# Splitting the pass-one low-part work of the cached product between VectorE and a TensorE subtraction evacuated by ScalarE

A Trainium2 kernel in raw Bass, reviewed for correctness before it was run.

## The reference

~~~python
import numpy as np
import jax
import jax.numpy as jnp
def _softmax(x, axis=-1):
    return jax.nn.softmax(x, axis=axis)
def _gelu(x):
    return jax.nn.gelu(x, approximate=True)
def _silu(x):
    return jax.nn.silu(x)
def _sigmoid(x):
    return jax.nn.sigmoid(x)
def _layernorm(x, axis=-1, eps=1e-05):
    m = jnp.mean(x, axis=axis, keepdims=True)
    v = jnp.var(x, axis=axis, keepdims=True)
    return (x - m) / jnp.sqrt(v + eps)
def _scatter_add(tgt, idx, src, axis=0):
    return tgt.at[idx].add(src)
def _segment_sum(src, seg, n):
    return jax.ops.segment_sum(src, seg, n)
kernel_name = 'mk_adj_preln_d1_adj_r2_1bcdfb'
def setup_inputs(seed: int=0):
    np.random.seed(seed)
    _w = jnp.asarray
    def _rec_inputs():
        import jax
        import jax.numpy as jnp
        _gk = jax.random.key(seed)
        x = 7.22e-05 + 1 * jax.random.normal(jax.random.fold_in(_gk, 1), (64, 128, 1024), jnp.float32)
        _a = jax.random.bernoulli(jax.random.fold_in(_gk, 2), 0.015625, (128, 128))
        _a = jnp.logical_or(_a, jnp.swapaxes(_a, -1, -2))
        _a = jnp.logical_or(_a, jnp.eye(128, dtype=bool))
        _af = _a.astype(jnp.float32)
        _af = _af * jax.random.uniform(jax.random.fold_in(_gk, 3), (128, 128), jnp.float32, 0.05, 0.27663)
        adj = _af
        return (x, adj)
    x, adj = _rec_inputs()
    def _L0_gnn_setup():
        import jax, jax.numpy as jnp
        import numpy as np
        N, B, T = (1024, 16, 128)
        key = jax.random.key(seed)
        k1, k2, k3, k4 = jax.random.split(key, 4)
        x = jax.random.normal(k1, (B, T, N), dtype=jnp.float32)
        weight = jax.random.normal(k2, (T, T), dtype=jnp.float32) * (1.0 / np.sqrt(T))
        bias = jax.random.normal(k3, (T,), dtype=jnp.float32) * 0.01
        u = jax.random.uniform(k4, (N * N, 2), dtype=jnp.float32, minval=1e-06, maxval=1.0 - 1e-06)
        gumbel = -jnp.log(-jnp.log(u))
        return {'x': x, 'weight': weight, 'bias': bias, 'gumbel': gumbel}
    _L0_gnn_all = _L0_gnn_setup()
    _L0_gnn_in = {k: v for k, v in _L0_gnn_all.items() if k in ('bias', 'gumbel')}
    del _L0_gnn_all
    return {'x': x, 'adj': adj, 'L0_gnn_bias': _L0_gnn_in['bias'], 'L0_gnn_gumbel': _L0_gnn_in['gumbel']}
def reference(x, adj, L0_gnn_bias, L0_gnn_gumbel):
    import jax
    import jax.numpy as jnp
    def _L0_gnn_ref(x, weight, bias, gumbel):
        import jax, jax.numpy as jnp
        import numpy as np
        N, B, T = (1024, 16, 128)
        xp = jnp.transpose(x, (2, 0, 1))
        n = xp.shape[0]
        xs = jax.lax.stop_gradient(xp)
        x_avg = xs.mean(axis=1)
        x_norm = x_avg / jnp.maximum(jnp.linalg.norm(x_avg, axis=-1, keepdims=True), 1e-12)
        sim = (x_norm @ x_norm.T + 1.0) * 0.5
        sim_flat = sim.reshape(-1)
        score0 = sim_flat + gumbel[:, 0]
        score1 = 1.0 - sim_flat + gumbel[:, 1]
        adj = (score0 > score1).astype(xp.dtype).reshape(n, n)
        adj_sym = jnp.clip(adj + adj.T, 0.0, 1.0)
        nmask = jnp.clip(adj_sym + jnp.eye(n, dtype=xp.dtype), 0.0, 1.0)
        common = nmask @ nmask.T
        max_common = common.max()
        valid = adj_sym * (common > 1.0).astype(xp.dtype) > 0
        struct = jnp.where(valid, common / max_common * common, 0.0)
        W = adj * struct
        deg = W.sum(axis=0)
        dinv = jnp.where(deg > 0, deg ** (-0.5), 0.0)
        Wn = dinv[:, None] * W * dinv[None, :]
        xw = jnp.einsum('nbt,to->nbo', xp, weight)
        out = jnp.einsum('sd,sbt->dbt', Wn, xw) + bias
        return jnp.transpose(out, (1, 2, 0))
    h = jnp.maximum(_layernorm(x, axis=-1), 0.0)
    x = x + _L0_gnn_ref(h, adj, L0_gnn_bias, L0_gnn_gumbel)
    return x
_drawn_inputs = setup_inputs
def setup_inputs(seed=0):
    import zlib
    import numpy as np
    out = dict(_drawn_inputs(seed))
    spreads = {}
    factors = {'L0_gnn_bias': 6.086, 'L0_gnn_gumbel': 8.0}
    for name, (base, spread) in spreads.items():
        noise = np.random.default_rng([zlib.crc32(name.encode()), seed]).standard_normal(out[name].shape)
        drawn = base * np.exp(spread * noise) if base else spread * noise
        out[name] = jnp.asarray(drawn.astype(out[name].dtype))
    for name, factor in factors.items():
        out[name] = (out[name] * factor).astype(out[name].dtype)
    return out
~~~

## The kernel before

This version passed the check below.

Parts that the change does not touch are left out, as marked.

~~~python
from contextlib import ExitStack
import concourse.bass as bass
from concourse import mybir
def bass_preln_graph_layer(
    nc: bass.Bass,
    x: bass.AP,
    adj: bass.AP,
    bias: bass.AP,
    gumbel: bass.AP,
    out: bass.AP,
):
    fp32 = mybir.dt.float32
    fp16 = mybir.dt.float16
    bf16 = mybir.dt.bfloat16
    int32 = mybir.dt.int32
    ALU = mybir.AluOpType
    ACT = mybir.ActivationFunctionType
    AX = mybir.AxisListType
    B, T, N = x.shape
    P = 128
    NB = N // P
    HALF = 512
    GROUPS = B // 4
    STREAMED = 3
    G_RING = 6
    LN_EPS = 1e-5
    NORM_EPS = 1e-12
    W_TOP = 2.0 ** 9
    H_UP = 2.0 ** 10
    B_UP = 2.0 ** 12
    C_DOWN = 1.0 / 8
    A_ONE = C_DOWN ** 2
    TINY = 1e-18
    EXPONENT = 0x7F800000
    def entry(g, k):
        return g if k == STREAMED else GROUPS + STREAMED * g + k
    PIECES = [(i, 0, N) for i in range(NB - 1)] + [(NB - 1, 0, HALF), (NB - 1, HALF, N)]
    gumbel_block = gumbel.rearrange("(i p j) c -> i p (j c)", p=P, j=N)
    ctx = ExitStack()
    with ctx:
        def sb(name, shape, dt=fp32):
            return ctx.enter_context(nc.sbuf_tensor(name, shape, dt))
        def sem(name):
            return ctx.enter_context(nc.semaphore(name))
# ... lines 45 to 70 left out
        x_sq = xring[:, 6, :]
        diag_n = xring[:, 7, :]
        xw_uf = xw_u[:, :, :, :].rearrange("p k a n -> p (k a n)").bitcast(fp32)
        a_hi = adj_m
        a_lo = goutf.bitcast(fp16).rearrange("p (a n) -> p a n", n=N)
        h32_first = [xw_uf[:, N:2 * N], xw_uf[:, 2 * N:3 * N], rs_row[:, :]]
        h32_later = [region_a[:, k, :] for k in range(STREAMED)]
        h16 = [hring[:, k, :].bitcast(fp16).rearrange("p (a n) -> p a n", n=N) for k in range(STREAMED)]
        diag_c = gout[:, 1, 0:HALF].bitcast(bf16)
        diag_r = gout[:, 2, :]
        ones_b = gout[:, 3, 0:P // 2].bitcast(bf16)
        w_in = gout[:, 3, 0:P]
        w_t = gout[:, 3, P:2 * P]
        w_s = sb("w_s", [P, P])
        w16 = sb("w16", [P, 2, P], fp16)
        ones16 = sb("ones16", [P, 2], fp16)
        ident = sb("ident", [P, P])
        ident16 = sb("ident16", [P, P], fp16)
        ones = sb("ones", [P, P])
        bias_c = sb("bias_c", [P, 1])
        l1 = sb("l1", [P, 1])
        w_pow = sb("w_pow", [P, 1])
        w_up = sb("w_up", [P, 1])
        w_back = sb("w_back", [P, 1])
        stats = sb("stats", [P, 2, 4, 2, 6])
        mv = sb("mv", [P, 2, 4, 2])
        ve4 = sb("ve4", [P, 2, 4])
        sd = sb("sd", [P, 2, 4])
        y0 = sb("y0", [P, 2, 4])
        nt = sb("nt", [P, 2, 4])
        rstd = sb("rstd", [P, 2, 4])
        nmr = sb("nmr", [P, 2, 4])
        threes = sb("threes", [P, 4])
        zeros = sb("zeros", [P, 4])
        wait_pad = sb("wait_pad", [P, 1])
        col_v = sb("col_v", [P, NB])
        col_s = sb("col_s", [P, NB])
# ... lines 108 to 111 left out
        dinv_up = sb("dinv_up", [P, NB])
        dinv16 = sb("dinv16", [P, NB], fp16)
        s_col = sb("s_col", [P, NB])
        c_col = sb("c_col", [P, NB])
        r_col = sb("r_col", [P, NB])
        psum = ctx.enter_context(nc.psum_tensor("psum", [P, 8 * HALF], fp32))
        big = [psum[:, 0:N], psum[:, N:2 * N]]
        xwp = [psum[:, 2 * N:3 * N], psum[:, 3 * N:4 * N]]
        sum_ps = big[0]
        wt_ps = big[1][:, 0:P]
        ws_ps = big[1][:, HALF:HALF + P]
        norm_ps = big[1][:, 0:NB]
        deg_ps = xwp[0][:, 0:NB]
        s_ps = xwp[0][:, HALF:HALF + NB]
        c_ps = xwp[0]
        r_ps = xwp[0]
        sym_ps = big + xwp
        consts = sem("consts")
        w_loaded = sem("w_loaded")
        bias_loaded = sem("bias_loaded")
        w_turned = sem("w_turned")
        w_scaled = sem("w_scaled")
        w_back_turned = sem("w_back_turned")
        w_ready = sem("w_ready")
        x_loaded = [sem(f"x_loaded{s}") for s in range(16)]
        g_loaded = [sem(f"g_loaded{s}") for s in range(G_RING)]
        dve_step = sem("dve_step")
        pool_step = sem("pool_step")
        stats_made = sem("stats_made")
        mv_made = sem("mv_made")
        ve_made = sem("ve_made")
        sd_made = sem("sd_made")
        y0_made = sem("y0_made")
        rstd_made = sem("rstd_made")
        h_made = sem("h_made")
        h_used = sem("h_used")
        pool_added = sem("pool_added")
        xw_done = sem("xw_done")
        hi_made = sem("hi_made")
        lo_made = sem("lo_made")
        xsum_made = sem("xsum_made")
        sq_made = sem("sq_made")
        norm_done = sem("norm_done")
        normv_made = sem("normv_made")
        norms_made = sem("norms_made")
        diagn_made = sem("diagn_made")
        rnrow_done = sem("rnrow_done")
        xnrm_made = sem("xnrm_made")
        sim_done = sem("sim_done")
        simh_made = sem("simh_made")
        onem_made = sem("onem_made")
        score0_made = sem("score0_made")
        score1_made = sem("score1_made")
        adj_made = sem("adj_made")
        sym_done = sem("sym_done")
        nm_even = sem("nm_even")
        nm_odd = sem("nm_odd")
        common_done = sem("common_done")
# ... lines 170 to 207 left out
        block = ctx.enter_context(nc.Block())
        def cached_xw(g, part):
            at = (g * 2 + part) * N
            return cache[:, bass.ds(at, N)]
        @block.sync
        def _(sp):
# ... lines 214 to 251 left out
                    store(it * 2 + s // 4, s % 4)
                    load_x(s, it * 2 + (s // 4 + 2), s % 4)
            for s in range(8):
                store(GROUPS - 2 + s // 4, s % 4)
            for k in range(4):
                sp.wait_ge(out_stored[k], 16 * GROUPS)
        @block.gpsimd
        def _(pool):
            step = [0]
            def link(ins):
                step[0] += 1
                ins.then_inc(pool_step, 1)
                pool.wait_ge(pool_step, step[0])
            link(nc.gpsimd.memset(ident[:, :], 0.0))
            link(nc.gpsimd.affine_select(out=ident[:, :], in_=ident[:, :], compare_op=ALU.not_equal, fill=1.0,
                                         base=0, pattern=[[-1, P]], channel_multiplier=1))
            nc.gpsimd.tensor_copy(ident16[:, :], ident[:, :]).then_inc(consts, 1)
            link(nc.gpsimd.memset(ones16[:, :], 1.0))
            nc.gpsimd.memset(ones[:, :], 1.0).then_inc(consts, 1)
            link(nc.gpsimd.memset(threes[:, :], 3.0))
            link(nc.gpsimd.memset(zeros[:, :], 0.0))
            nc.gpsimd.memset(pool_sum, 0.0).then_inc(pool_added, 1)
            def newton(q, kk, y_ready, count, signal, base):
                pool.wait_ge(y_ready, count)
                y, v, t, r, m = y0[:, q, 0:kk], ve4[:, q, 0:kk], nt[:, q, 0:kk], rstd[:, q, 0:kk], nmr[:, q, 0:kk]
                nc.gpsimd.tensor_tensor(t, y, y, ALU.mult).then_inc(pool_step, 1)
                pool.wait_ge(pool_step, base + 1)
                nc.gpsimd.tensor_tensor(t, t, v, ALU.mult).then_inc(pool_step, 1)
                pool.wait_ge(pool_step, base + 2)
                nc.gpsimd.tensor_tensor(t, threes[:, 0:kk], t, ALU.subtract).then_inc(pool_step, 1)
                pool.wait_ge(pool_step, base + 3)
                nc.gpsimd.tensor_tensor(r, y, t, ALU.mult).then_inc(pool_step, 1)
                pool.wait_ge(pool_step, base + 4)
                nc.gpsimd.tensor_tensor(m, mv[:, q, 0:kk, 0], r, ALU.mult).then_inc(pool_step, 1)
                pool.wait_ge(pool_step, base + 5)
                nc.gpsimd.tensor_tensor(m, zeros[:, 0:kk], m, ALU.subtract).then_inc(signal, 1)
            base1 = step[0]
            def add(it, u, k):
                pool.wait_ge(h_made, it * 16 + (4 * u + k + 1))
                pool.wait_ge(pool_added, it * 8 + (2 * u + k + 1))
                nc.gpsimd.tensor_tensor(pool_sum, pool_sum, h1[(4 * u + k) % 8], ALU.add).then_inc(pool_added, 1)
            def pass1(it, first):
                for u in range(4):
                    newton(u % 2, 4, y0_made, it * 4 + (u + 1), rstd_made, it * 20 + (base1 + 5 * u))
                    if not (first and u == 0):
                        add(*((it, u - 1) if u else (it - 1, 3)), 1)
                    add(it, u, 0)
            pass1(0, True)
            with pool.Fori(1, GROUPS // 4) as it:
                pass1(it, False)
            add(GROUPS // 4 - 1, 3, 1)
            for i in range(NB):
                pool.wait_ge(onem_made, i + 1)
                pool.wait_ge(g_loaded[i % G_RING], 16 * (i // G_RING + 1))
                if i >= 2:
                    pool.wait_ge(adj_made, i - 1)
                nc.gpsimd.tensor_tensor(score1[i % 2], one_m[i % 2], gum[i % G_RING][:, 1:2 * N:2],
                                        ALU.add).then_inc(score1_made, 1)
            base2 = base1 + 5 * GROUPS
            newton(0, STREAMED, p_y0, 1, p_rstd, base2)
            for i in range(NB - 1):
                pool.wait_ge(ahi_made, i + 1)
                nc.gpsimd.tensor_tensor(a_lo[:, i, :], a_m[:, i, :], a_hi[:, i, :],
                                        ALU.subtract).then_inc(alo_pool, 1)
            pool.wait_ge(deg_done, 1)
            nc.gpsimd.memset(ones_b, 1.0).then_inc(onesb_made, 1)
            pool.wait_ge(rcol_made, 1)
            for j in range(NB):
                last = nc.gpsimd.tensor_tensor(diag_r[:, j * P:(j + 1) * P], ident[:, :],
                                               r_col[:, j:j + 1].to_broadcast([P, P]), ALU.mult)
            last.then_inc(diagr_made, 1)
            for i in range(0, NB, 2):
                pool.wait_ge(bhi_made, i + 1)
                nc.gpsimd.tensor_tensor(b_lo[:, i, :], a_m[:, i, :], b_hi[:, i, :],
                                        ALU.subtract).then_inc(blo_pool, 1)
            with pool.Fori(1, GROUPS) as g:
                newton(0, STREAMED, p_y0, g + 1, p_rstd, g * 5 + base2)
        @block.scalar
        def _(act):
            def normalise(x_tile, h_tile, q, k, signal):
                ins = nc.scalar.activation(h_tile, x_tile, ACT.Relu, bias=nmr[:, q, k:k + 1],
                                           scale=rstd[:, q, k:k + 1])
                if signal is not None:
                    ins.then_inc(signal, 1)
            def root(q, kk, signal):
                nc.scalar.activation(sd[:, q, 0:kk], ve4[:, q, 0:kk], ACT.Sqrt).then_inc(signal, 1)
            def hi_cached(g, u):
                act.wait_ge(xw_done, g + 1)
                nc.scalar.activation(cached_xw(g, 0), xwp[u], ACT.Copy).then_inc(hi_made, 1)
            act.wait_ge(ve_made, 1)
            root(0, 4, sd_made)
            def pass1(it, first, last):
                for u in range(4):
                    g = it * 4 + u
                    act.wait_ge(rstd_made, g + 1)
                    for k in range(4):
                        if not (first and u < 2):
                            if k < 2:
                                act.wait_ge(pool_added, g * 2 + (k - 2))
                            else:
                                act.wait_ge(h_used if k == 2 else xw_done, g * 2 - 3 if k == 2 else g - 1)
                        normalise(x1[4 * u + k], h1[(4 * u + k) % 8], u % 2, k, h_made)
                    if not (last and u == 3):
                        act.wait_ge(ve_made, g + 2)
                        root((u + 1) % 2, 4, sd_made)
                    if not (first and u == 0):
                        hi_cached(g - 1, (u + 1) % 2)
            pass1(0, True, False)
            with act.Fori(1, GROUPS // 4 - 1) as it:
                pass1(it, False, False)
            pass1(GROUPS // 4 - 1, False, True)
            act.wait_ge(xsum_made, 1)
            nc.scalar.activation(x_sq, x_sum, ACT.Square).then_inc(sq_made, 1)
            hi_cached(GROUPS - 1, 1)
            act.wait_ge(normv_made, 1)
            nc.scalar.activation(col_s[:, :], col_v[:, :], ACT.Sqrt).then_inc(norms_made, 1)
            for i in range(NB):
                act.wait_ge(sim_done, i + 1)
                if i >= 2:
                    act.wait_ge(score0_made, i - 1)
                nc.scalar.activation(sim_h[i % 2], big[i % 2], ACT.Copy, scale=0.5, bias=0.5).then_inc(simh_made, 1)
                act.wait_ge(simh_made, i + 1)
                if i >= 2:
                    act.wait_ge(score1_made, i - 1)
                nc.scalar.activation(one_m[i % 2], sim_h[i % 2], ACT.Copy, scale=-1.0, bias=1.0).then_inc(onem_made, 1)
            for i in range(0, NB, 2):
                act.wait_ge(sym_done, i + 1)
                nc.scalar.activation(nm_m[:, i, :], sym_ps[i % 4], ACT.Sign).then_inc(nm_even, 1)
            def normalise_streamed(x_tile, h32, k):
                normalise(x_tile, h32, 0, k, None)
                normalise(x_tile, h16[k][:, 0, :], 0, k, p_h)
            def high_a(p):
                i, c0, c1 = PIECES[p]
                act.wait_ge(a_made, p + 1)
                nc.scalar.activation(a_hi[:, i, c0:c1], a_m[:, i, c0:c1], ACT.Copy).then_inc(ahi_made, 1)
            for p, (i, c0, c1) in enumerate(PIECES):
                act.wait_ge(common_done, p + 1)
                nc.scalar.activation(a_m[:, i, c0:c1], big[i % 2][:, c0:c1], ACT.Square,
                                     scale=C_DOWN).then_inc(sq_common, 1)
# ... lines 391 to 393 left out
                if i == 0:
                    act.wait_ge(p_ve, 1)
                    root(0, STREAMED, p_sd)
                if i >= 1:
                    high_a(i - 1)
                    k = (i - 1) // 2
                    if i == 1:
                        act.wait_ge(p_rstd, 1)
                    if i % 2 == 1 and k < STREAMED:
                        normalise(x1[k], h32_first[k], 0, k, None)
                    elif k < STREAMED:
                        normalise(x1[k], h16[k][:, 0, :], 0, k, p_h)
            high_a(len(PIECES) - 1)
            def hi_streamed(n, k, src=xwp[1]):
                act.wait_ge(p_xw, n + 1)
                nc.scalar.activation(xw_u[:, k, 0, :], src, ACT.Copy, scale=1.0 / H_UP).then_inc(p_hi, 1)
            hi_streamed(0, 0)
            act.wait_ge(degv_made, 1)
            nc.scalar.activation(col_s[:, :], col_v[:, :], ACT.Sqrt).then_inc(degs_made, 1)
            hi_streamed(1, 1, big[0])
            for i in range(NB):
                act.wait_ge(b_made, i + 1)
                nc.scalar.activation(b_hi[:, i, :], a_m[:, i, :], ACT.Copy).then_inc(bhi_made, 1)
            hi_streamed(2, 2)
            act.wait_ge(rrow_done, 1)
            nc.scalar.activation(rs_row[:, :], r_ps, ACT.Copy).then_inc(rrow_made, 1)
            def pass2(it, us):
                for u in us:
                    g = it * 2 + u
                    act.wait_ge(p_ve, g + 2)
                    root(0, STREAMED, p_sd)
                    act.wait_ge(p_rstd, g + 2)
                    for k in range(STREAMED):
                        act.wait_ge(p_xw, g * 3 + (k + 1))
                        normalise_streamed(x1[4 * ((u + 1) % 2) + k], h32_later[k], k)
                    for k in range(STREAMED):
                        act.wait_ge(main_done, g * 4 + (k + 1))
                        hi_streamed(g * 3 + (k + 3), k)
            with act.Fori(0, GROUPS // 2 - 1) as it:
                pass2(it, (0, 1))
            pass2(GROUPS // 2 - 1, (0,))
        @block.vector
        def _(dve):
            step = [0]
            def link(ins):
                step[0] += 1
                ins.then_inc(dve_step, 1)
                dve.wait_ge(dve_step, step[0])
            def moments(x_tile, q, k, signal):
                nc.vector.bn_stats(stats[:, q, k, 0, :], x_tile[:, 0:HALF])
                nc.vector.bn_stats(stats[:, q, k, 1, :], x_tile[:, HALF:N]).then_inc(signal, 1)
            def variance(q, kk, up, stats_sem, n_stats, mv_sem, n_mv, ve_sem):
                dve.wait_ge(stats_sem, n_stats)
                nc.vector.memset(wait_pad[:, :], 0.0)
                for k in range(kk):
                    last = nc.vector.bn_aggr(mv[:, q, k, :], stats[:, q, k, :, :])
                last.then_inc(mv_sem, 1)
                dve.wait_ge(mv_sem, n_mv)
                nc.vector.tensor_scalar(ve4[:, q, 0:kk], mv[:, q, 0:kk, 1], LN_EPS, 4.0 / up ** 2, ALU.add,
                                        ALU.mult).then_inc(ve_sem, 1)
            def lo_cached(g, u):
                dve.wait_ge(hi_made, g + 1)
                nc.vector.tensor_tensor(cached_xw(g, 1), xwp[u], cached_xw(g, 0), ALU.subtract).then_inc(lo_made, 1)
            def tile_moments(it, u, k):
                dve.wait_ge(x_loaded[4 * u + k], it * 16 + 16)
                moments(x1[4 * u + k], u % 2, k, stats_made)
            for k in range(4):
                tile_moments(0, 0, k)
            variance(0, 4, 1.0, stats_made, 4, mv_made, 1, ve_made)
            dve.wait_ge(w_turned, 1)
            link(nc.vector.tensor_reduce(l1[:, :], wt_ps, AX.X, ALU.add, apply_absolute_value=True))
            link(nc.vector.tensor_scalar(l1[:, :], l1[:, :], 1e-30, None, ALU.max))
            link(nc.vector.tensor_scalar(w_pow[:, :].bitcast(int32), l1[:, :].bitcast(int32), EXPONENT, None,
                                         ALU.bitwise_and))
            link(nc.vector.reciprocal(w_up[:, :], w_pow[:, :]))
            link(nc.vector.tensor_scalar(w_up[:, :], w_up[:, :], W_TOP, None, ALU.mult))
            link(nc.vector.tensor_scalar(w_back[:, :], w_pow[:, :], 1.0 / W_TOP, None, ALU.mult))
            nc.vector.tensor_scalar(w_t, wt_ps, w_up[:, 0:1], None, ALU.mult).then_inc(w_scaled, 1)
            dve.wait_ge(w_back_turned, 1)
            link(nc.vector.tensor_copy(w_s[:, :], ws_ps))
            link(nc.vector.tensor_copy(w16[:, 0, :], w_s[:, :]))
            nc.vector.tensor_tensor(w16[:, 1, :], w_s[:, :], w16[:, 0, :], ALU.subtract).then_inc(w_ready, 1)
            def pass1(it, first, last):
                for u in range(4):
                    g = it * 4 + u
                    more = not (last and u == 3)
                    nxt = (it, u + 1) if u < 3 else (it + 1, 0)
                    if more:
                        tile_moments(*nxt, 0)
                    dve.wait_ge(sd_made, g + 1)
                    nc.vector.reciprocal(y0[:, u % 2, :], sd[:, u % 2, :]).then_inc(y0_made, 1)
                    if more:
                        for k in range(1, 4):
                            tile_moments(*nxt, k)
                    if not (first and u < 2):
                        lo_cached(g - 2, u % 2)
                    if more:
                        variance((u + 1) % 2, 4, 1.0, stats_made, g * 4 + 8, mv_made, g + 2, ve_made)
            pass1(0, True, False)
            with dve.Fori(1, GROUPS // 4 - 1) as it:
                pass1(it, False, False)
            pass1(GROUPS // 4 - 1, False, True)
            dve.wait_ge(h_used, 2 * GROUPS)
            dve.wait_ge(pool_added, 2 * GROUPS + 1)
            nc.vector.tensor_tensor(x_sum, sum_ps, pool_sum, ALU.add).then_inc(xsum_made, 1)
            def refine(v, y):
                link(nc.vector.tensor_tensor(col_t[:, :], y, y, ALU.mult))
                link(nc.vector.tensor_tensor(col_t[:, :], col_t[:, :], v, ALU.mult))
                link(nc.vector.tensor_scalar(col_t[:, :], col_t[:, :], -0.5, 1.5, ALU.mult, ALU.add))
                link(nc.vector.tensor_tensor(y, y, col_t[:, :], ALU.mult))
            dve.wait_ge(norm_done, 1)
            nc.vector.tensor_copy(col_v[:, :], norm_ps).then_inc(normv_made, 1)
            dve.wait_ge(norms_made, 1)
            link(nc.vector.tensor_scalar(col_y[:, :], col_s[:, :], TINY, None, ALU.max))
            link(nc.vector.reciprocal(rnorm[:, :], col_y[:, :]))
            dve.wait_ge(normv_made, 1)
            refine(col_v[:, :], rnorm[:, :])
            link(nc.vector.tensor_scalar(rnorm[:, :], rnorm[:, :], 1.0 / (B * NORM_EPS), None, ALU.min))
            for j in range(NB):
                last = nc.vector.tensor_scalar(diag_n[:, j * P:(j + 1) * P], ident[:, :], rnorm[:, j:j + 1], None,
                                               ALU.mult)
            last.then_inc(diagn_made, 1)
            lo_cached(GROUPS - 2, 0)
            lo_cached(GROUPS - 1, 1)
            dve.wait_ge(rnrow_done, 1)
            dve.wait_ge(xsum_made, 1)
# ... lines 520 to 544 left out
            def low_h(n, h32, k):
                dve.wait_ge(p_h, n + 1)
                nc.vector.tensor_tensor(h16[k][:, 1, :], h32, h16[k][:, 0, :], ALU.subtract).then_inc(p_hlo, 1)
            def low_a(p):
                i, c0, c1 = PIECES[p]
                dve.wait_ge(ahi_made, p + 1)
                nc.vector.tensor_tensor(a_lo[:, i, c0:c1], a_m[:, i, c0:c1], a_hi[:, i, c0:c1],
                                        ALU.subtract).then_inc(alo_dve, 1)
            for p, (i, c0, c1) in enumerate(PIECES):
                dve.wait_ge(sq_common, p + 1)
# ... lines 555 to 575 left out
            nc.vector.scalar_tensor_tensor(out=dinv[:, :], in0=col_v[:, :], scalar=0.0, in1=dinv[:, :],
                                           op0=ALU.is_gt, op1=ALU.mult).then_inc(dinv_made, 1)
            def lo_streamed(n, k, src=xwp[1]):
                dve.wait_ge(p_hi, n + 1)
                nc.vector.scalar_tensor_tensor(out=xw_u[:, k, 1, :], in0=src, scalar=1.0 / H_UP,
                                               in1=xw_u[:, k, 0, :], op0=ALU.mult, op1=ALU.subtract).then_inc(p_lo, 1)
            dve.wait_ge(dinv_made, 1)
            nc.vector.tensor_copy(dinv16[:, :], dinv[:, :]).then_inc(dinv16_made, 1)
# ... lines 584 to 606 left out
            for i in range(1, NB, 2):
                dve.wait_ge(bhi_made, i + 1)
                nc.vector.tensor_tensor(b_lo[:, i, :], a_m[:, i, :], b_hi[:, i, :],
                                        ALU.subtract).then_inc(blo_dve, 1)
            prepare(0, 0, 0)
            lo_streamed(2, 2)
            dve.wait_ge(bias_loaded, 16)
            dve.wait_ge(rrow_made, 1)
            def finish(it, s, first):
                g, k = it * 2 + s // 4, s % 4
                dve.wait_ge(main_done, g * 4 + (k + 1))
# ... lines 618 to 623 left out
                nc.vector.scalar_tensor_tensor(out=gout[:, k, :], in0=gout[:, k, :], scalar=bias_c[:, 0:1],
                                               in1=x1[s], op0=ALU.add, op1=ALU.add).then_inc(out_made, 1)
            def pass2(it, first, last):
                for u in range(2):
                    g = it * 2 + u
# ... lines 629 to 634 left out
                    for k in range(4):
                        finish(it, 4 * u + k, first)
                        if more and k == 0:
                            for kk in range(STREAMED):
                                low_h(g * 3 + (kk + 3), h32_later[kk], kk)
                        if more and k >= 1:
                            lo_streamed(g * 3 + (k + 2), k - 1)
            pass2(0, True, False)
            with dve.Fori(1, GROUPS // 2 - 1) as it:
                pass2(it, False, False)
            pass2(GROUPS // 2 - 1, False, True)
        @block.tensor
        def _(pe):
            pe.wait_ge(consts, 2)
            pe.wait_ge(w_loaded, 16)
            nc.tensor.transpose(wt_ps, w_in, ident[:, :]).then_inc(w_turned, 1)
            pe.wait_ge(w_scaled, 1)
            nc.tensor.transpose(ws_ps, w_t, ident[:, :]).then_inc(w_back_turned, 1)
            pe.wait_ge(w_ready, 1)
            def make_xw(dst, h_tile, signal):
                for j in range(NB):
                    mm = nc.tensor.matmul(dst[:, j * P:(j + 1) * P], h_tile[:, j * P:(j + 1) * P], w_s[:, :],
                                          start=True, stop=True)
                mm.then_inc(signal, 1)
            def pass1(it, first, last):
                for u in range(4):
                    g = it * 4 + u
                    for k in (2, 3):
                        h_tile = h1[(4 * u + k) % 8]
                        pe.wait_ge(h_made, g * 4 + (k + 1))
                        for c in range(0, N, HALF):
                            mm = nc.tensor.matmul(sum_ps[:, c:c + HALF], ident[:, :], h_tile[:, c:c + HALF],
                                                  start=(first and u == 0 and k == 2),
                                                  stop=(last and u == 3 and k == 3), skip_group_check=True)
                        mm.then_inc(h_used, 1)
                    if not (first and u < 2):
                        pe.wait_ge(lo_made, g - 1)
                    make_xw(xwp[u % 2], h_tile, xw_done)
            pass1(0, True, False)
            with pe.Fori(1, GROUPS // 4 - 1) as it:
                pass1(it, False, False)
            pass1(GROUPS // 4 - 1, False, True)
            def spread(dst, diag, ready, signal):
                pe.wait_ge(ready, 1)
                for j in range(NB):
                    mm = nc.tensor.matmul(dst[:, j * P:(j + 1) * P], ones[:, :], diag[:, j * P:(j + 1) * P],
                                          start=True, stop=True)
                mm.then_inc(signal, 1)
            pe.wait_ge(sq_made, 1)
            for j in range(NB):
                mm = nc.tensor.matmul(norm_ps[:, j:j + 1], x_sq[:, j * P:(j + 1) * P], ones[:, 0:1],
                                      start=True, stop=True)
            mm.then_inc(norm_done, 1)
            spread(big[1], diag_n, diagn_made, rnrow_done)
            pe.wait_ge(xnrm_made, 1)
            for i in range(NB):
                if i >= 2:
                    pe.wait_ge(simh_made, i - 1)
                for c in range(0, N, HALF):
                    mm = nc.tensor.matmul(big[i % 2][:, c:c + HALF], x_nrm[:, i * P:(i + 1) * P],
                                          x_nrm[:, c:c + HALF], start=True, stop=True)
                mm.then_inc(sim_done, 1)
            pe.wait_ge(adj_made, NB)
            pe.wait_ge(simh_made, NB)
            pe.wait_ge(lo_made, GROUPS)
            for i in range(NB):
                if i >= 4:
                    pe.wait_ge(nm_odd if i % 2 else nm_even, i // 2 - 1)
                dst = sym_ps[i % 4]
                for c in range(0, N, HALF):
                    nc.tensor.matmul(dst[:, c:c + HALF], ident16[:, :], adj_m[:, i, c:c + HALF],
                                     start=True, stop=False, skip_group_check=True)
                for j in range(NB):
                    nc.tensor.matmul(dst[:, j * P:(j + 1) * P], adj_m[:, j, i * P:(i + 1) * P], ident16[:, :],
                                     start=False, stop=False, skip_group_check=True)
                nc.tensor.matmul(dst[:, i * P:(i + 1) * P], ident16[:, :], ident16[:, :],
                                 start=False, stop=True, skip_group_check=True).then_inc(sym_done, 1)
            def degree(p):
                i, c0, c1 = PIECES[p]
                pe.wait_ge(alo_pool if i < NB - 1 else alo_dve, i + 1 if i < NB - 1 else p - (NB - 2))
                for part in (a_hi, a_lo):
                    for j in range(c0 // P, c1 // P):
                        mm = nc.tensor.matmul(deg_ps[:, j:j + 1], part[:, i, j * P:(j + 1) * P], ones16[:, 0:1],
                                              start=(i == 0 and j == 0 and part is a_hi),
                                              stop=(i == NB - 1 and part is a_lo), skip_group_check=True)
                return mm
            pe.wait_ge(nm_even, 3)
            for i, c0, c1 in PIECES:
                if i >= 2:
                    pe.wait_ge(sq_common, i - 1)
                for kb in range(NB):
                    if i == 0:
                        pe.wait_ge(nm_odd if kb % 2 else nm_even, kb // 2 + 1)
                    for c in range(c0, c1, HALF):
                        mm = nc.tensor.matmul(big[i % 2][:, c:c + HALF], nm_m[:, kb, i * P:(i + 1) * P],
                                              nm_m[:, kb, c:c + HALF], start=(kb == 0), stop=(kb == NB - 1))
                mm.then_inc(common_done, 1)
                if i >= 3 and c0 == 0:
                    degree(i - 3)
            def xw_streamed(n, k, n_out, dst=xwp[1]):
                pe.wait_ge(p_hlo, n + 1)
                if n_out is not None:
                    pe.wait_ge(p_lo, n_out)
                pairs = ((0, 0), (0, 1), (1, 0))
                for j in range(NB):
                    for a, b in pairs:
                        mm = nc.tensor.matmul(dst[:, j * P:(j + 1) * P], h16[k][:, a, j * P:(j + 1) * P],
                                              w16[:, b, :], start=((a, b) == pairs[0]), stop=((a, b) == pairs[-1]))
                mm.then_inc(p_xw, 1)
            degree(NB - 3)
            xw_streamed(0, 0, None)
# ... lines 746 to 751 left out
            for j in range(NB):
                for i in range(NB):
                    mm = nc.tensor.matmul(s_ps[:, j:j + 1], a_hi[:, i, j * P:(j + 1) * P], dinv16[:, i:i + 1],
                                          start=(i == 0), stop=(i == NB - 1))
            mm.then_inc(s_done, 1)
            pe.wait_ge(onesb_made, 1)
            for j in range(NB):
                pe.wait_ge(diagc_made, j + 1)
                mm = nc.tensor.matmul(c_ps[:, j * P:(j + 1) * P], ones_b, diag_c[:, j * P:(j + 1) * P],
                                      start=True, stop=True)
            mm.then_inc(crow_done, 1)
            xw_streamed(2, 2, 1)
            pe.wait_ge(p_lo, 2)
# ... lines 765 to 774 left out
            for k in (0, 1):
                for j in range(NB):
                    if k == 0:
                        pe.wait_ge(blo_dve if j % 2 else blo_pool, j // 2 + 1)
                    for c in range(0, N, HALF):
                        mm = nc.tensor.matmul(big[k][:, c:c + HALF], xw_u[:, k, 0, j * P:(j + 1) * P],
                                              b_lo[:, j, c:c + HALF], start=False, stop=(j == NB - 1))
                mm.then_inc(main_done, 1)
            def node_product(k, hi, lo):
                dst = big[k % 2]
                for j in range(NB):
                    for xw, parts in ((hi, (b_hi, b_lo)), (lo, (b_hi,))):
                        for part in parts:
                            for c in range(0, N, HALF):
                                mm = nc.tensor.matmul(dst[:, c:c + HALF], xw[:, j * P:(j + 1) * P],
                                                      part[:, j, c:c + HALF],
                                                      start=(j == 0 and xw is hi and part is b_hi),
                                                      stop=(j == NB - 1 and xw is lo))
                mm.then_inc(main_done, 1)
            def pass2(it, first, last):
                for u in range(2):
                    g = it * 2 + u
# ... lines 797 to 810 left out
_INS = ['x', 'adj', 'L0_gnn_bias', 'L0_gnn_gumbel']
_OUTS = [((64, 128, 1024), 'float32')]
def kernel(**inputs):
# ... lines 814 to 819 left out
    for name in _INS:
        a = _np.ascontiguousarray(inputs[name])
        arrays[f"in_{name}_dram"] = a
        args.append(nc.dram_tensor(f"in_{name}_dram", a.shape, _mybir.dt.from_np(a.dtype), kind="ExternalInput").ap())
    for i, (shape, dtype) in enumerate(_OUTS):
        dt = _mybir.dt.from_np(_np.dtype(dtype))
        args.append(nc.dram_tensor(f"out_{i}_dram", shape, dt, kind="ExternalOutput").ap())
# ... lines 827 to 831 left out
~~~

## The change

In pass one, each group's cached product `xw` is stored as a rounded high part plus a low remainder, and VectorE computed every remainder. The change moves the odd groups off VectorE. TensorE adds `minus16` (a negative identity) times the stored high part into the still resident PSUM product, and ScalarE copies the remainder into the cache. Even groups and the final group stay on VectorE, `lo_made` becomes `lo_dve` and `lo_act`, and the square root moves ahead of the last normalise so that VectorE and Pool start the next group sooner.

~~~diff
--- before.py
+++ after.py
@@ -85,8 +85,9 @@
         w16 = sb("w16", [P, 2, P], fp16)
         ones16 = sb("ones16", [P, 2], fp16)
         ident = sb("ident", [P, P])
         ident16 = sb("ident16", [P, P], fp16)
+        minus16 = sb("minus16", [P, P], fp16)
         ones = sb("ones", [P, P])
         bias_c = sb("bias_c", [P, 1])
         l1 = sb("l1", [P, 1])
         w_pow = sb("w_pow", [P, 1])
@@ -147,9 +148,11 @@
         h_used = sem("h_used")
         pool_added = sem("pool_added")
         xw_done = sem("xw_done")
         hi_made = sem("hi_made")
-        lo_made = sem("lo_made")
+        hi_taken = sem("hi_taken")
+        lo_dve = sem("lo_dve")
+        lo_act = sem("lo_act")
         xsum_made = sem("xsum_made")
         sq_made = sem("sq_made")
         norm_done = sem("norm_done")
         normv_made = sem("normv_made")
@@ -266,8 +269,11 @@
             link(nc.gpsimd.affine_select(out=ident[:, :], in_=ident[:, :], compare_op=ALU.not_equal, fill=1.0,
                                          base=0, pattern=[[-1, P]], channel_multiplier=1))
             nc.gpsimd.tensor_copy(ident16[:, :], ident[:, :]).then_inc(consts, 1)
             link(nc.gpsimd.memset(ones16[:, :], 1.0))
+            link(nc.gpsimd.memset(minus16[:, :], 0.0))
+            link(nc.gpsimd.affine_select(out=minus16[:, :], in_=minus16[:, :], compare_op=ALU.not_equal, fill=-1.0,
+                                         base=0, pattern=[[-1, P]], channel_multiplier=1))
             nc.gpsimd.memset(ones[:, :], 1.0).then_inc(consts, 1)
             link(nc.gpsimd.memset(threes[:, :], 3.0))
             link(nc.gpsimd.memset(zeros[:, :], 0.0))
             nc.gpsimd.memset(pool_sum, 0.0).then_inc(pool_added, 1)
@@ -337,8 +343,10 @@
                 nc.scalar.activation(sd[:, q, 0:kk], ve4[:, q, 0:kk], ACT.Sqrt).then_inc(signal, 1)
             def hi_cached(g, u):
                 act.wait_ge(xw_done, g + 1)
                 nc.scalar.activation(cached_xw(g, 0), xwp[u], ACT.Copy).then_inc(hi_made, 1)
+            def lo_odd(g):
+                nc.scalar.activation(cached_xw(g, 1), xwp[1], ACT.Copy).then_inc(lo_act, 1)
             act.wait_ge(ve_made, 1)
             root(0, 4, sd_made)
             def pass1(it, first, last):
                 for u in range(4):
@@ -349,12 +357,15 @@
                             if k < 2:
                                 act.wait_ge(pool_added, g * 2 + (k - 2))
                             else:
                                 act.wait_ge(h_used if k == 2 else xw_done, g * 2 - 3 if k == 2 else g - 1)
+                        if k == 3 and not (last and u == 3):
+                            act.wait_ge(ve_made, g + 2)
+                            root((u + 1) % 2, 4, sd_made)
+                        if k == 2 and u % 2 == 1 and not (first and u == 1):
+                            act.wait_ge(hi_taken, it * 2 + (u - 1) // 2)
+                            lo_odd(g - 2)
                         normalise(x1[4 * u + k], h1[(4 * u + k) % 8], u % 2, k, h_made)
-                    if not (last and u == 3):
-                        act.wait_ge(ve_made, g + 2)
-                        root((u + 1) % 2, 4, sd_made)
                     if not (first and u == 0):
                         hi_cached(g - 1, (u + 1) % 2)
             pass1(0, True, False)
             with act.Fori(1, GROUPS // 4 - 1) as it:
@@ -452,9 +463,9 @@
                 nc.vector.tensor_scalar(ve4[:, q, 0:kk], mv[:, q, 0:kk, 1], LN_EPS, 4.0 / up ** 2, ALU.add,
                                         ALU.mult).then_inc(ve_sem, 1)
             def lo_cached(g, u):
                 dve.wait_ge(hi_made, g + 1)
-                nc.vector.tensor_tensor(cached_xw(g, 1), xwp[u], cached_xw(g, 0), ALU.subtract).then_inc(lo_made, 1)
+                nc.vector.tensor_tensor(cached_xw(g, 1), xwp[u], cached_xw(g, 0), ALU.subtract).then_inc(lo_dve, 1)
             def tile_moments(it, u, k):
                 dve.wait_ge(x_loaded[4 * u + k], it * 16 + 16)
                 moments(x1[4 * u + k], u % 2, k, stats_made)
             for k in range(4):
@@ -484,10 +495,10 @@
                     nc.vector.reciprocal(y0[:, u % 2, :], sd[:, u % 2, :]).then_inc(y0_made, 1)
                     if more:
                         for k in range(1, 4):
                             tile_moments(*nxt, k)
-                    if not (first and u < 2):
-                        lo_cached(g - 2, u % 2)
+                    if u % 2 == 0 and not (first and u == 0):
+                        lo_cached(g - 2, 0)
                     if more:
                         variance((u + 1) % 2, 4, 1.0, stats_made, g * 4 + 8, mv_made, g + 2, ve_made)
             pass1(0, True, False)
             with dve.Fori(1, GROUPS // 4 - 1) as it:
@@ -667,10 +678,17 @@
                                                   start=(first and u == 0 and k == 2),
                                                   stop=(last and u == 3 and k == 3), skip_group_check=True)
                         mm.then_inc(h_used, 1)
                     if not (first and u < 2):
-                        pe.wait_ge(lo_made, g - 1)
+                        pe.wait_ge(lo_act if u % 2 else lo_dve, it * 2 + u // 2)
                     make_xw(xwp[u % 2], h_tile, xw_done)
+                    if u % 2 == 0 and not (first and u == 0):
+                        pe.wait_ge(hi_made, g)
+                        for c in range(0, N, HALF):
+                            mm = nc.tensor.matmul(xwp[1][:, c:c + HALF], minus16[:, :],
+                                                  cached_xw(g - 1, 0)[:, c:c + HALF],
+                                                  start=False, stop=True, skip_group_check=True)
+                        mm.then_inc(hi_taken, 1)
             pass1(0, True, False)
             with pe.Fori(1, GROUPS // 4 - 1) as it:
                 pass1(it, False, False)
             pass1(GROUPS // 4 - 1, False, True)
@@ -695,9 +713,9 @@
                                           x_nrm[:, c:c + HALF], start=True, stop=True)
                 mm.then_inc(sim_done, 1)
             pe.wait_ge(adj_made, NB)
             pe.wait_ge(simh_made, NB)
-            pe.wait_ge(lo_made, GROUPS)
+            pe.wait_ge(lo_dve, GROUPS // 2 + 1)
             for i in range(NB):
                 if i >= 4:
                     pe.wait_ge(nm_odd if i % 2 else nm_even, i // 2 - 1)
                 dst = sym_ps[i % 4]
~~~

## The check

The check is the build for the chip, then a run in the instruction-level simulator with its race detector on. The run must end, and the outputs must be finite and agree with the reference within bounds. The ways it can end:

A. it passes
B. a data race: two accesses to the same memory (SBUF, PSUM or DRAM) that nothing orders, a PSUM bank conflict among them
C. a semaphore race: a wait that different increments can meet, or an increment or clear that is not ordered with a wait and can change what the wait sees
D. deadlock or hang: instructions wait on each other for ever, whether the build finds the cycle, the simulator stops, or the run times out
E. NaN or inf turns up in an output or on the way
F. wrong values: finite, but they differ from the reference by more than the check allows
G. a read of memory that was never written or still holds another tile's data, or an access out of bounds
H. the build refuses the kernel: no space, an operand or instruction that the hardware rules do not allow, or a check of the builder such as low-precision accumulation
I. the chip stops the program with an error

## The review, before the run

**PSUM accumulation in `xwp[1]` (least trust).** The new matmul uses `start=False` over 512 columns, `xwp[1][:, c:c + HALF]`. It subtracts only where the written-bits are still set.

The product it should subtract from comes from `make_xw`. That function issues one matmul per 128-column slice, each with `start=True, stop=True`.

The Trainium skill's PSUM page says a starting matmul clears the bits of its whole 2 KiB bank on the quadrants it writes. It then sets bits only for its own columns. The data survives either way, so the old evacuate-only use was safe.

One bank holds four slices. After j=0..3 only columns 384–511 of the first bank have bits set, and after j=4..7 only columns 896–1023 of the second.

The `minus16` matmul therefore adds in those two slices. It overwrites columns 0–383 and 512–895 with `-hi`.

The old kernel shows that the simulator follows the whole-bank rule. `degree` starts only at `i == 0 and j == 0`, yet `deg_ps` columns 1–7 lie in a bank that the `sym_ps` matmuls had already written. If the clear covered only the written columns, that passing version would have added onto stale values. `skip_group_check=True` also takes away a check that might have objected.

**Size of the error.** ScalarE's `lo_odd` stores `lo = -hi` for node blocks 0–2 and 4–6 of odd groups 1 to 13. In `node_product`, `hi·b_hi + hi·b_lo + lo·b_hi` then collapses to `hi·b_lo`, which is nearly zero.

About three quarters of the aggregation vanishes in 7 of the 64 batch tiles. Mean `h` is about 0.4, an `adj` column sums to roughly 0.8, and `Wn` behaves roughly like an average. The lost term is about 0.2–0.3 beside an `x` of unit spread. Everything stays finite.

**Semaphore counts, GROUPS = 16, four trips.**
- `hi_taken`: one increment in trip 0 (u=2), then two per trip, 7 in all. ScalarE's `it * 2 + (u - 1) // 2` asks for 1, 2, …, 7, each supplied by the preceding even group. Safe.
- `lo_act`: 1 + 2·3 = 7. TensorE's `it * 2 + u // 2` at odd u asks for at most 7. Safe.
- `lo_dve`: 7 in the loop plus groups 14 and 15 afterwards makes 9, matching `GROUPS // 2 + 1`. Group 15 gets no `minus16` matmul and is subtracted by VectorE. Safe.
- Each new semaphore has one incrementing engine and is never cleared in the code shown.

**Ordering on `xwp[1]`.** ScalarE reads the high part after `xw_done`. TensorE writes after `pe.wait_ge(hi_made, g)`. ScalarE reads the remainder after `hi_taken`. The next `make_xw` waits for `lo_act`. No unordered pair and no bank conflict appears; `xwp[0]` sits in other banks and is guarded by `lo_dve`.

**Deadlock.** ScalarE at odd g waits for TensorE's work in group g-1. That needs `hi_made >= g-1`, given at the end of ScalarE's group g-1. The moved `root` waits for `ve_made >= g + 2`; VectorE's own waits on ScalarE on the path there are `sd_made >= g + 1` and `hi_made >= g - 1`, both already given. No cycle.

**Moved `root`.** `sd[:, (u + 1) % 2]` was last read by the reciprocal of group g-1. That is ordered by `rstd_made >= g + 1` through Pool and `y0_made`. Safe.

**Constants.** The `minus16` memset and select are both linked on `pool_step` before the `ones` memset that raises `consts` to 2, and TensorE waits for 2. `base1` is taken after them, so the Newton counts shift correctly.

**Build.** `minus16` costs 256 bytes per partition, and there are two more semaphores. The register-offset moving operand resembles the existing cached operands. The left-out lines could hide a tight SBUF budget, but nothing shown suggests a refusal.

**Cache.** Each `cached_xw` slot is written once. TensorE's last `lo_act` wait and the `lo_dve` wait of 9 come before pass two reads them.

Chances: A 5%, B 3%, C 1%, D 2%, E 1%, F 83%, G 1%, H 3%, I 1%.
Forecast: F.

## The result

The version gave wrong values.

~~~text
output 0 (64, 128, 1024): relative error 8.514e-02 (under 2e-2 is asked for); farthest at (9, 85, 359): 1.9092779159545898 for 2.545807361602783
~~~

## The repair

A later version passed the same check. Against the failing version:

~~~diff
--- before.py
+++ after.py
@@ -659,41 +659,41 @@
             pe.wait_ge(consts, 2)
             pe.wait_ge(w_loaded, 16)
             nc.tensor.transpose(wt_ps, w_in, ident[:, :]).then_inc(w_turned, 1)
             pe.wait_ge(w_scaled, 1)
             nc.tensor.transpose(ws_ps, w_t, ident[:, :]).then_inc(w_back_turned, 1)
             pe.wait_ge(w_ready, 1)
             def make_xw(dst, h_tile, signal):
                 for j in range(NB):
                     mm = nc.tensor.matmul(dst[:, j * P:(j + 1) * P], h_tile[:, j * P:(j + 1) * P], w_s[:, :],
-                                          start=True, stop=True)
+                                          start=(j * P % HALF == 0), stop=False, skip_group_check=True)
                 mm.then_inc(signal, 1)
             def pass1(it, first, last):
                 for u in range(4):
                     g = it * 4 + u
                     for k in (2, 3):
                         h_tile = h1[(4 * u + k) % 8]
                         pe.wait_ge(h_made, g * 4 + (k + 1))
                         for c in range(0, N, HALF):
                             mm = nc.tensor.matmul(sum_ps[:, c:c + HALF], ident[:, :], h_tile[:, c:c + HALF],
                                                   start=(first and u == 0 and k == 2),
                                                   stop=(last and u == 3 and k == 3), skip_group_check=True)
                         mm.then_inc(h_used, 1)
-                    if not (first and u < 2):
-                        pe.wait_ge(lo_act if u % 2 else lo_dve, it * 2 + u // 2)
-                    make_xw(xwp[u % 2], h_tile, xw_done)
                     if u % 2 == 0 and not (first and u == 0):
                         pe.wait_ge(hi_made, g)
                         for c in range(0, N, HALF):
                             mm = nc.tensor.matmul(xwp[1][:, c:c + HALF], minus16[:, :],
                                                   cached_xw(g - 1, 0)[:, c:c + HALF],
                                                   start=False, stop=True, skip_group_check=True)
                         mm.then_inc(hi_taken, 1)
+                    if not (first and u < 2):
+                        pe.wait_ge(lo_act if u % 2 else lo_dve, it * 2 + u // 2)
+                    make_xw(xwp[u % 2], h_tile, xw_done)
             pass1(0, True, False)
             with pe.Fori(1, GROUPS // 4 - 1) as it:
                 pass1(it, False, False)
             pass1(GROUPS // 4 - 1, False, True)
             def spread(dst, diag, ready, signal):
                 pe.wait_ge(ready, 1)
                 for j in range(NB):
                     mm = nc.tensor.matmul(dst[:, j * P:(j + 1) * P], ones[:, :], diag[:, j * P:(j + 1) * P],
                                           start=True, stop=True)
~~~

## Which parts matter

Each of these was run through the same check:

- only the part of the repair at lines 668 to 668 (from `start=True, stop=True)`) of the failing version: passed the check
- only the part of the repair at lines 681 to 683 (from `if not (first and u < 2):`) of the failing version: deadlocked ("DeadlockException: Deadlock detected! / simulate(): machine quiescent with 53 timeline(s) still parked — deadlock: /   core 0 I-1432: parked on SemWait { wait: SyncWait { sync_type: semaphore, id: 141, ant_name: Some("hi_made"), wait_mode: sem_ge_imm, wait_value: Some(1), wait_reg: None }, receive_overhead_ns: 7 }")
- only the part of the repair at lines 691 to 691 (from `pass1(0, True, False)`) of the failing version: read memory that it had not written, or went out of bounds ("RuntimeError: Attempt to read data for psum tensor psum (id: 1) accessed memory that's partially uninitialized")

## Why

**The fault.** Two pieces of code do not fit together. `make_xw` writes `xwp[1]` as eight matmuls of 128 columns, each with `start=True, stop=True`. The new subtraction then runs `minus16` over `xwp[1][:, c:c + HALF]`, 512 columns at a time, with `start=False`. It relies on every column still being marked as written.

The Trainium skill's PSUM page says that a starting matmul clears the written-bits of its whole 2 KiB bank on the quadrants it writes. It leaves the data and then marks only its own columns. One bank holds 512 fp32 columns, which is four slices.

After j = 0 to 3 only columns 384–511 are marked. After j = 4 to 7 only columns 896–1023 are marked. On those two slices the subtraction adds `-hi` to the product. On columns 0–383 and 512–895 it overwrites the product with `-hi`.

**How the message comes about.** `lo_odd` copies that region into `cached_xw(g, 1)`. Over six of the eight node blocks the low part is `-hi`. In `node_product` the terms `hi·b_hi + hi·b_lo + lo·b_hi` then lose `hi·b_hi` and keep only `hi·b_lo`.

The subtraction runs at even g from 2 to 14, so groups 1, 3, 5, 7, 9, 11 and 13 are hit. `make_xw` receives the tile of k = 3, and `entry(g, 3)` is g, so these are batch tiles 1 to 13, odd. The farthest element, `(9, 85, 359)`, lies in one of them, and a positive contribution is missing: 1.909 stands for 2.546.

If the relative error is a root-mean-square ratio, 8.514e-02 over 7 of 64 tiles means about 0.26 within each bad tile. That fits the loss of most of the aggregation beside a residual `x` of unit spread. The tool does not print which norm it uses.

The old version used the same `make_xw` safely, because engines only read its result and nothing accumulated onto that result.

**The repair.** The changed line 668 alone passed. With `start=(j * P % HALF == 0)` only the first slice of each bank clears the bits. The next three find their bits clear, overwrite, and mark themselves. All 1024 columns are then marked, and `minus16` subtracts everywhere. This cures the fault; it does not quieten the check.

That line also sets `stop=False` and `skip_group_check=True`. Neither was run apart from the `start` change. That page says the last-matmul flag has no observable effect on hardware, so `start` is taken to be what changes the values. The line without `skip_group_check=True` is not run.

**The move.** The rest of the repair puts the subtraction ahead of the `lo` wait and of `make_xw`. Line 668 passed without it, so it has nothing to do with the wrong values. The two partial runs are halves of this move and say nothing about the fault:
- Deleting lines 681–683 alone removes `make_xw` from pass one, so `xw_done` never rises. ScalarE stops at its first `hi_cached(0, 0)`, in u = 1. VectorE comes to `lo_cached(0, 0)` in u = 2 and waits for `hi_made` to reach 1, the value in the message. VectorE waits for ScalarE, and ScalarE waits for a product that TensorE no longer makes.
- The insertion at line 691 alone calls `make_xw` twice per group, so `xw_done` counts double. ScalarE's wait for group 1's product can then be met by group 0's two increments, before `xwp[1]` is fully written. That fits the uninitialised PSUM read, but the message does not name the instruction.

The whole move without line 668 is not run. By the code it would still give wrong values.

## On a chip

Yes: the Trainium skill's PSUM page reports this as measured on trn2, where a starting matmul clears the bits of the whole bank on its quadrants and a later matmul without the flag overwrites where the bit is clear. The chip would raise no error and would give wrong sums of the same kind in the odd cached tiles 1 to 13; the kernel itself was not run on a chip here.

## The review in hindsight

The review named the cause and the letter. The deciding step was to set the 128-column `start=True` slices of `make_xw` beside the 512-column `start=False` matmul and count which columns stay marked: "only columns 384–511 of the first bank have bits set". It then argued from `degree`, with its single start, that the simulator clears the whole bank. The full-bank `sym_ps` matmuls had indeed marked `deg_ps` columns 1–7 before, but that argument is not conclusive. The stale values there are at most 3, while a degree sums many squares of common counts over 8, so adding onto them could also have passed the check. The failing run and the pass of line 668 alone are the better evidence.

The list of affected groups, 1 to 13 odd, agrees with the failing element in batch tile 9. The estimate of 0.2–0.3 per bad tile agrees with 8.514e-02 if the error is a root-mean-square ratio. The semaphore counts and the absence of a cycle are borne out by the run of line 668 alone, which kept every line of the change and passed.

## What to carry to other kernels

When a change adds an accumulating matmul onto a PSUM result that until then was only read, go back to how that result was written. If it was built from several disjoint column slices of one 2 KiB bank on the same quadrants, each with `start=True`, only the slice issued last is still marked, and a later `start=False` matmul overwrites the others. Put the start on the first matmul issued in each bank only, check that it covers the quadrants of the remaining slices and that the slices use disjoint columns, and let the remaining slices overwrite through their cleared bits. A writer that is correct for plain evacuation is not thereby correct for accumulation.
